# GNN edge phase: earlier first sorted group, the bf16 three-way split of A in four pieces interleaved with the loop, and the range checks moved into the sort's step list

A Trainium2 kernel in Tile, reviewed for correctness before it was run.

## The reference

~~~python
import numpy as np
import jax
import jax.numpy as jnp
def _softmax(x, axis=-1):
    return jax.nn.softmax(x, axis=axis)
def _gelu(x):
    return jax.nn.gelu(x, approximate=True)
def _silu(x):
    return jax.nn.silu(x)
def _sigmoid(x):
    return jax.nn.sigmoid(x)
def _layernorm(x, axis=-1, eps=1e-05):
    m = jnp.mean(x, axis=axis, keepdims=True)
    v = jnp.var(x, axis=axis, keepdims=True)
    return (x - m) / jnp.sqrt(v + eps)
def _scatter_add(tgt, idx, src, axis=0):
    return tgt.at[idx].add(src)
def _segment_sum(src, seg, n):
    return jax.ops.segment_sum(src, seg, n)
kernel_name = 'mk_gnn_resnorm_d1_gnn_r8_b32963'
def setup_inputs(seed: int=0):
    np.random.seed(seed)
    _w = jnp.asarray
    def _rec_inputs():
        import jax
        import jax.numpy as jnp
        _gk = jax.random.key(seed)
        x = -0.000202 + 1 * jax.random.normal(jax.random.fold_in(_gk, 1), (6250, 128), jnp.float32)
        src = jax.random.randint(jax.random.fold_in(_gk, 2), (100000,), 0, 6250, jnp.int32)
        dst = jax.random.randint(jax.random.fold_in(_gk, 3), (100000,), 0, 6250, jnp.int32)
        _o = jnp.argsort(dst, stable=True)
        src = src[_o]
        dst = dst[_o]
        edge_attr_4 = 0.000714719 + 1.00021 * jax.random.normal(jax.random.fold_in(_gk, 11), (100000, 4), jnp.float32)
        return (x, src, dst, edge_attr_4)
    x, src, dst, edge_attr_4 = _rec_inputs()
    def _L0_gnn_setup():
        import jax, jax.numpy as jnp
        import numpy as np
        N = 6250
        E = 100000
        H = 128
        ED = 4
        def layer_norm(x, g, b, eps=1e-05):
            mu = jnp.mean(x, axis=-1, keepdims=True)
            var = jnp.mean(jnp.square(x - mu), axis=-1, keepdims=True)
            return (x - mu) * jax.lax.rsqrt(var + eps) * g + b
        key = jax.random.key(seed)
        ks = jax.random.split(key, 12)
        def lin(k, fan_in, fan_out):
            bound = 1.0 / np.sqrt(fan_in)
            kw, kb = jax.random.split(k)
            W = jax.random.uniform(kw, (fan_in, fan_out), minval=-bound, maxval=bound, dtype=jnp.float32)
            b = jax.random.uniform(kb, (fan_out,), minval=-bound, maxval=bound, dtype=jnp.float32)
            return (W, b)
        node_features = jax.random.normal(ks[0], (N, H), dtype=jnp.float32)
        edge_index = jax.random.randint(ks[1], (2, E), 0, N, dtype=jnp.int32)
        edge_features = jax.random.normal(ks[2], (E, ED), dtype=jnp.float32)
        mW1, mb1 = lin(ks[3], 2 * H + ED, H)
        mW2, mb2 = lin(ks[4], H, H)
        uW1, ub1 = lin(ks[5], 2 * H, H)
        uW2, ub2 = lin(ks[6], H, H)
        ln_g = jnp.ones((H,), dtype=jnp.float32)
        ln_b = jnp.zeros((H,), dtype=jnp.float32)
        return {'node_features': node_features, 'edge_features': edge_features, 'mW1': mW1, 'mb1': mb1, 'mW2': mW2, 'mb2': mb2, 'uW1': uW1, 'ub1': ub1, 'uW2': uW2, 'ub2': ub2, 'ln_g': ln_g, 'ln_b': ln_b, 'edge_index': edge_index}
    _L0_gnn_all = _L0_gnn_setup()
    _L0_gnn_in = {k: v for k, v in _L0_gnn_all.items() if k in ('mW1', 'mb1', 'mW2', 'mb2', 'uW1', 'ub1', 'uW2', 'ub2', 'ln_g', 'ln_b')}
    del _L0_gnn_all
    return {'x': x, 'src': src, 'dst': dst, 'edge_attr_4': edge_attr_4, 'L0_gnn_mW1': _L0_gnn_in['mW1'], 'L0_gnn_mb1': _L0_gnn_in['mb1'], 'L0_gnn_mW2': _L0_gnn_in['mW2'], 'L0_gnn_mb2': _L0_gnn_in['mb2'], 'L0_gnn_uW1': _L0_gnn_in['uW1'], 'L0_gnn_ub1': _L0_gnn_in['ub1'], 'L0_gnn_uW2': _L0_gnn_in['uW2'], 'L0_gnn_ub2': _L0_gnn_in['ub2'], 'L0_gnn_ln_g': _L0_gnn_in['ln_g'], 'L0_gnn_ln_b': _L0_gnn_in['ln_b']}
def reference(x, src, dst, edge_attr_4, L0_gnn_mW1, L0_gnn_mb1, L0_gnn_mW2, L0_gnn_mb2, L0_gnn_uW1, L0_gnn_ub1, L0_gnn_uW2, L0_gnn_ub2, L0_gnn_ln_g, L0_gnn_ln_b):
    import jax
    import jax.numpy as jnp
    def _L0_gnn_ref(node_features, edge_features, mW1, mb1, mW2, mb2, uW1, ub1, uW2, ub2, ln_g, ln_b, edge_index):
        import jax, jax.numpy as jnp
        import numpy as np
        N = 6250
        E = 100000
        H = 128
        ED = 4
        def layer_norm(x, g, b, eps=1e-05):
            mu = jnp.mean(x, axis=-1, keepdims=True)
            var = jnp.mean(jnp.square(x - mu), axis=-1, keepdims=True)
            return (x - mu) * jax.lax.rsqrt(var + eps) * g + b
        src = edge_index[0]
        dst = edge_index[1]
        msg_in = jnp.concatenate([node_features[src], node_features[dst], edge_features], axis=1)
        h = jax.nn.silu(msg_in @ mW1 + mb1)
        messages = h @ mW2 + mb2
        aggregated = jax.ops.segment_sum(messages, dst, num_segments=N)
        upd_in = jnp.concatenate([node_features, aggregated], axis=1)
        u = jax.nn.silu(upd_in @ uW1 + ub1)
        updated = u @ uW2 + ub2
        return layer_norm(node_features + updated, ln_g, ln_b)
    edge_index = jnp.stack([src, dst])
    x = _layernorm(x + _L0_gnn_ref(x, edge_attr_4, L0_gnn_mW1, L0_gnn_mb1, L0_gnn_mW2, L0_gnn_mb2, L0_gnn_uW1, L0_gnn_ub1, L0_gnn_uW2, L0_gnn_ub2, L0_gnn_ln_g, L0_gnn_ln_b, edge_index), axis=-1)
    return x
~~~

## The kernel before

This version passed the check below.

Parts that the change does not touch are left out, as marked.

~~~python
from contextlib import ExitStack
from bisect import bisect_right
from math import ceil, floor, prod, sqrt
import concourse.bass as bass
import concourse.tile as tile
from concourse import mybir
from concourse.masks import make_identity
from concourse._compat import with_exitstack
F32 = mybir.dt.float32
I32 = mybir.dt.int32
F16 = mybir.dt.float16
BF16 = mybir.dt.bfloat16
AF = mybir.ActivationFunctionType
OP = mybir.AluOpType
AX = mybir.AxisListType
ENG = mybir.EngineType
PSUM = bass.MemoryType.PSUM
DRAM = bass.MemoryType.DRAM
P = 128
EPS = 1e-5
IN_RANGE = "indices of nodes, which the reference takes to be in range"
@with_exitstack
# ... lines 23 to 40 left out
):
    nc = tc.nc
    N, H = x.shape
    E, ED = edge_attr.shape
    assert H == P and mW1.shape[0] == 2 * H + ED
    NT = -(-N // P)
    NP = NT * P
    G = 8
    GE = G * P
    NG = -(-E // GE)
    assert NG <= P
    W = 80
    WS = 112
    NW = NP + W
    AW = 768
    K1 = W + ED
    RB = 14
    AHEAD = 4
    LEAD = 3
    PACE = 3.5
    NEAR = 2.5
    RAW = 5
    NM = 4
    NST = 3
    NC = 10
    EC = E // NC
    EQ = 80
    EJ = EC // EQ
    TI = -(-E // P)
    SQ = 112
    SK = NG * G // SQ
    assert NG % RB == 0 and EC * NC == E and EJ * EQ == EC and SQ * SK == NG * G
    BN = 4
    batches = [(BN * k, BN) for k in range(NT // BN - 1)]
    rest_t = NT - BN * len(batches)
    batches += [(NT - rest_t, rest_t - 2), (NT - 2, 2)]
    NB = len(batches)
    last = [G * k + G for k in range(NB - 2)] + [NG - 4, NG - 1]
    assert rest_t == 5 and last[NB - 3] == NG - 10
    Q0, QD, QN = 17, 5, 16
    by_sort = {Q0 + QD * q: q for q in range(QN)}
    listed = [g for g in range(NG) if g not in by_sort]
    R = QN * G
    SORTED = Q0 - 9
    S0 = 96
    HB = GE // 2
    SLACK = 400.0
    LISTS = 3
    assert R % 32 == 0 and W <= S0 and S0 + G * ED == P and listed[RAW] == RAW
    def turn_of(g):
        return listed.index(g)
# ... lines 92 to 95 left out
    def made_for(g):
        stage = stage_of(g - 4) - 1 if g in by_sort else turn_of(g) - LEAD
        return max(k for k in range(NB) if k < 2 or x_stage(k) + 2 < stage)
    def ahead(g, n):
        i = listed.index(g) + n
        return listed[i] if i < len(listed) else NG
    def window(b, half):
        def edge(node, sign):
            q = node * GE / N
            return q + sign * (sqrt(16 * max(q - q * q / GE, 0.0) + SLACK) + 1.5)
        lo = max(floor(edge(b * P, -1)), half * HB)
        hi = min(ceil(edge(min(b * P + P - 1, N - 1), 1)) + 1, half * HB + HB)
        return lo, hi
    consts = ctx.enter_context(tc.tile_pool(name="consts", bufs=1))
    dram = ctx.enter_context(tc.tile_pool(name="dram", bufs=1, space=DRAM))
    def groups(n, g):
        return [(i, min(g, n - i)) for i in range(0, n, g)]
    def tiles_of(g):
        return min(G, TI - g * G)
    def batch_of(g):
        return next(k for k in range(NB) if g <= last[k])
    def bcast(name, row):
        t = consts.tile([P, H], F32, name=name)
# ... lines 119 to 121 left out
    def counted(ins, to, share=1.0):
        work_at.append(work_at[-1] + share * max(P, prod(to.shape[1:])))
        product_at.append(ins)
    def matmul(to, *operands, share=1.0, **flags):
# ... lines 126 to 130 left out
    kept = edges.enter_context(tc.tile_pool(name="kept", bufs=1))
    gath = edges.enter_context(tc.tile_pool(name="gath", bufs=AHEAD + 2))
    work = edges.enter_context(tc.tile_pool(name="edge", bufs=2))
    node = edges.enter_context(tc.tile_pool(name="node", bufs=2))
    ps = edges.enter_context(tc.tile_pool(name="edge_ps", bufs=2, space=PSUM))
    ps1 = edges.enter_context(tc.tile_pool(name="one_ps", bufs=1, space=PSUM))
    start = ExitStack()
    first = start.enter_context(tc.tile_pool(name="first", bufs=1, side="right"))
    def wide():
        return ps.tile([P, G, P], F32, name="pre")
    def narrow():
        return ps1.tile([P, 2 * P], F32, name="pt")
    def bank():
        return ps1.tile([P, BN, P], F32, name="pn")
    src_l = first.tile([SQ, SK, P], I32, name="src_l")
# ... lines 146 to 148 left out
    w1 = consts.tile([P, 2, H], F32, name="w1")
    xs, xT = {}, {}
    def load_x(eng, k, pool, **kw):
        i0, n = batches[k]
        xs[k] = pool.tile([P, BN, H], F32, **kw)
        if i0 + n > nf:
            nc.vector.memset(xs[k][:, nf - i0, :], 0.0)
            eng.dma_start(xs[k][: N - nf * P, nf - i0, :], x[nf * P :])
        n = min(n, nf - i0)
        eng.dma_start(
            xs[k][:, :n, :], x[i0 * P : (i0 + n) * P].rearrange("(i p) c -> p i c", p=P)
        )
    def load_first(k):
        eng = nc.sync if k % 2 else nc.scalar
        if k < 2:
            load_x(eng, k, node, name="x", bufs=3)
        else:
            load_x(eng, k, first, name="xf", bufs=NX)
    load_first(0)
    load_first(1)
    nc.scalar.dma_start(w1, mW1[: 2 * H].rearrange("(s k) f -> k s f", k=P))
    NX = 8
    for k in range(2, 2 + NX):
        load_first(k)
    ident = consts.tile([P, P], F32, name="ident")
    make_identity(nc, ident)
    w_row_i = first.tile([P, W], I32, name="w_row_i")
    nc.gpsimd.iota(w_row_i, pattern=[[1, W]], base=0, channel_multiplier=0)
    p_row_i = first.tile([P, G], I32, name="p_row_i")
    nc.gpsimd.iota(p_row_i, pattern=[[P, G]], base=0, channel_multiplier=1)
    src_i = consts.tile([P, NG, G], I32, name="src_i")
    src_s = src_i.rearrange("c g i -> c (g i)")
    src_0 = first.tile([SQ, P], F32, name="src_0")
# ... lines 182 to 185 left out
    tab_a = dram.tile([NP, H], F32, name="tab_a")
    tab_b = dram.tile([NW, H], F32, name="tab_b")
    sd = dram.tile([4, QN * GE], F16, name="sd")
    ea_d = dram.tile([ED, NG * GE], F32, name="ea_d")
    rows, bases, near = {}, {}, {}
    paced, begun = [], {}
    def fetch(g):
        if g >= NG:
            return
        rows[g] = gath.tile([P, G, H], F32, name="ga")
        for i in range(tiles_of(g)):
            ins = nc.gpsimd.indirect_dma_start(
                out=rows[g][:, i, :],
                out_offset=None,
                in_=x if g < RAW else tab_a[:, :],
                in_offset=bass.IndirectOffsetOnAxis(ap=src_i[:, g, i : i + 1], axis=0),
            )
# ... lines 203 to 205 left out
    floor_i = first.tile([1, NG], I32, name="floor_i")
    ceil_i = first.tile([1, (NB + 1) * G], I32, name="ceil_i")
# ... lines 208 to 213 left out
    pos_i = first.tile([R, P], I32, name="pos_i")
# ... lines 215 to 218 left out
    dst_l = first.tile([P, GE], I32, name="dst_l")
    full, rest = divmod(E, GE)
    low = full // 32 * 32
    if rest:
        nc.vector.memset(dst_l[low:NG], N)
    nc.sync.dma_start(dst_l[:low], dst[: low * GE].rearrange("(p j) -> p j", j=GE))
    for k in range(low, full):
        nc.sync.dma_start(
            dst_l[k : k + 1], dst[k * GE : (k + 1) * GE].rearrange("(o j) -> o j", o=1)
# ... lines 228 to 233 left out
    w_row = ps1.tile([P, W], F32, name="w_row")
    A = kept.tile([P, NT, H], F32, name="A")
    nc.vector.tensor_copy(w_row, w_row_i)
    p_rows = consts.tile([P, G], F32, name="p_rows")
    nc.vector.tensor_copy(p_rows, p_row_i)
    p_col = p_rows[:, 0:1]
    p_less = consts.tile([P, G], F32, name="p_less")
    nc.vector.tensor_scalar(p_less, p_row_i, -1.0, None, op0=OP.mult)
    part_i = first.tile([P, 1], I32, name="part_i")
    nc.vector.tensor_scalar(part_i, p_row_i[:, 0:1], 2, None, op0=OP.logical_shift_right)
    part = consts.tile([P, 1], F32, name="part")
    nc.vector.tensor_scalar(part, part_i, -float(S0 // ED), None, op0=OP.add)
    ones = consts.tile([P, P], F32, name="ones")
    nc.vector.memset(ones, 1.0)
    eps = consts.tile([P, 1], F32, name="eps")
    nc.vector.memset(eps, EPS)
    zero = consts.tile([P, 1], F32, name="zero")
    nc.vector.memset(zero, 0.0)
    deg_s = []
    for k in range(3):
        deg_s.append(consts.tile([W, P], F32, name=f"deg_s{k}"))
        nc.vector.memset(deg_s[k], 0.0)
    def deg_at(g):
        s, i = divmod(g - 1, 4) if g else (-1, 0)
        return deg_s[(s + 1) % 3], 32 * i
    def deg_col(g):
        t, c = deg_at(g)
        return t[:, c : c + 1]
    rel = consts.tile([P, NG, G], F32, name="rel")
    base_p = consts.tile([P, NG], F32, name="base_p")
    base_i = consts.tile([1, NG], I32, name="base_i")
    off_i = consts.tile([1, NG], I32, name="off_i")
    bad_i = consts.tile([1, 1], I32, name="bad_i")
    rel_s = consts.tile([P, QN, G], F32, name="rel_s")
    apart = first.tile([R, 1], F32, name="apart")
    def to_row(col, n):
        pt = narrow()
        transpose(pt[0:1, :n], col, ident[:n, :n])
        return pt[0:1, :n]
    parts = {}
    def halves():
        return bank().rearrange("p i f -> p (i f)"), selected()
    def lists_1():
        base_c = first.tile([NG, 1], F32, name="base_c")
        nc.vector.tensor_copy(base_c, dst_l[:, 0:1])
        rel_n = first.tile([P, GE], F32, name="rel_n")[:NG]
        nc.vector.tensor_scalar(rel_n, dst_l, base_c, None, op0=OP.subtract)
        parts.update(base_c=base_c, rel_n=rel_n)
        nc.vector.memset(floor_i[:, 0:1], 0)
        nc.vector.memset(floor_i[:, last[NB - 2] + 1 :], batches[NB - 1][0] * P)
# ... lines 284 to 293 left out
    def lists_2():
        n = G // 2
        to = rel.rearrange("c g i -> c i g")
        for h, pt in enumerate(halves()):
            for i in range(n):
                at = (h * n + i) * P
                transpose(
                    pt[:, i * NG : (i + 1) * NG], parts["rel_n"][:, at : at + P], ident[:NG, :NG]
                )
            nc.vector.tensor_copy(
                to[:, h * n : h * n + n, :], pt[:, : n * NG].rearrange("c (i g) -> c i g", g=NG)
            )
        base_f = first.tile([1, NG], F32, name="base_f")
        nc.vector.tensor_copy(base_f, to_row(parts["base_c"], NG))
        parts["base_f"] = base_f
    def lists_3():
        base_f = parts["base_f"]
        p_b = narrow()
        matmul(p_b[:, :NG], ones[0:1, :], base_f, start=True, stop=True)
        nc.vector.tensor_scalar(base_p, p_b[:, :NG], p_col, None, op0=OP.add)
        off = first.tile([1, NG], F32, name="off")
        nc.vector.tensor_copy(off, floor_i)
        nc.vector.tensor_sub(off, base_f, off)
        nc.vector.tensor_scalar(off_i, off, 0.0, float(AW - W), op0=OP.max, op1=OP.min)
        lim = first.tile([1, NG], F32, name="lim")
        nc.vector.tensor_copy(lim, ceil_i[:, G // 2 : G // 2 + NG])
        nc.vector.tensor_tensor(base_i, base_f, lim, op=OP.min)
        parts.update(off=off, lim=lim)
    def rest_of_sources():
        src_n = first.tile([SQ, SK, P], F32, name="src_n")
# ... lines 324 to 327 left out
                transpose(pt[:, k * SQ : (k + 1) * SQ], src_n[:, k0 - 1 + k, :], ident[:SQ, :SQ])
            nc.vector.tensor_copy(src_s[:, k0 * SQ : (k0 + n) * SQ], pt[:, : n * SQ])
            k0 += n
    def checks(rel_n, base_f, off, lim, apart):
        far = first.tile([NG, 2], F32, name="far")
        nc.vector.tensor_reduce(far[:, 0:1], rel_n, AX.X, OP.max)
        nc.vector.tensor_reduce(far[:, 1:2], rel_n, AX.X, OP.min)
        mid = (W - 1) / 2
        nc.vector.tensor_scalar(far, far, -mid, None, op0=OP.add)
        nc.vector.tensor_mul(far, far, far)
        nc.vector.tensor_reduce(far[:, 0:1], far, AX.X, OP.max)
        worst = first.tile([1, 5], F32, name="worst")
        nc.vector.tensor_reduce(worst[:, 4:5], to_row(apart, R), AX.X, OP.max)
        nc.vector.tensor_scalar(worst[:, 4:5], worst[:, 4:5], -SLACK, None, op0=OP.add)
        nc.vector.tensor_reduce(worst[:, 0:1], to_row(far[:, 0:1], NG), AX.X, OP.max)
        nc.vector.tensor_scalar(worst[:, 0:1], worst[:, 0:1], -mid * mid, None, op0=OP.add)
        nc.vector.tensor_reduce(worst[:, 1:2], off, AX.X, OP.min)
        nc.vector.tensor_scalar(worst[:, 1:2], worst[:, 1:2], -1.0, None, op0=OP.mult)
        nc.vector.tensor_reduce(worst[:, 2:3], off, AX.X, OP.max)
        nc.vector.tensor_scalar(worst[:, 2:3], worst[:, 2:3], float(W - AW), None, op0=OP.add)
        nc.vector.tensor_sub(lim, base_f, lim)
        nc.vector.tensor_reduce(worst[:, 3:4], lim, AX.X, OP.max)
        nc.vector.tensor_reduce(worst[:, 0:1], worst, AX.X, OP.max)
        nc.vector.tensor_scalar(bad_i, worst[:, 0:1], 0.0, None, op0=OP.is_gt)
    turn = edges.enter_context(tc.tile_pool(name="turn", bufs=1))
    ea_l = {}
    def attributes(c):
        t = turn.tile([EQ, EJ * ED], F32, name="ea_l")
# ... lines 356 to 358 left out
    def attribute_rows(c):
        t = turn.tile([EQ, ED, EJ], F32, name="ea_t")
        nc.scalar.copy(t, ea_l.pop(c).rearrange("q (j d) -> q d j", d=ED))
        to = ea_d[:, c * EC : (c + 1) * EC]
        nc.scalar.dma_start(to.rearrange("d (q j) -> q d j", q=EQ), t)
    def destinations(g):
        near[g] = work.tile([P, GE], I32, name="near")[:W]
        n = min(GE, E - g * GE)
        if n < GE:
            nc.vector.memset(near[g][:, n:], N)
# ... lines 369 to 374 left out
    def turned_x(k, pt, pool, **kw):
# ... lines 376 to 378 left out
        xT[k] = pool.tile([P, BN * P], F32, **kw)
        nc.scalar.copy(xT[k][:, : n * P], pt[:, :n, :].rearrange("p i f -> p (i f)"))
    def product(k, part, pm):
        n = batches[k][1]
# ... lines 383 to 386 left out
    def make_b(k):
# ... lines 388 to 390 left out
        tb = node.tile([P, BN, H], F32, name="o")
# ... lines 392 to 398 left out
    def turned_first(k):
        pt = wide()
        if k < 2:
            turned_x(k, pt, node, name="xT", bufs=3)
        else:
            turned_x(k, pt, first, name="xT", bufs=2)
        return pt
# ... lines 406 to 423 left out
    for k in range(NM):
        mv.append(consts.tile([P, H], F32, name=f"mv{k}"))
# ... lines 426 to 428 left out
    def fill_ends():
        zeros = first.tile([W, H], F32, name="zeros")
        nc.vector.memset(zeros, 0.0)
        nc.sync.dma_start(tab_b[NP:NW], zeros)
        pad = first.tile([ED, NG * GE - E], F32, name="pad")
        nc.vector.memset(pad, 0.0)
        nc.sync.dma_start(ea_d[:, E:], pad)
    w2 = consts.tile([P, H], F32, name="w2")
    u1 = consts.tile([P, 2, H], F32, name="u1")
    u2 = consts.tile([P, H], F32, name="u2")
    mb2_row = consts.tile([1, H], F32, name="mb2_row")
    mb2_col = consts.tile([P, 1], F32, name="mb2_col")
    ub1_col = consts.tile([P, 1], F32, name="ub1_col")
    wc = consts.tile([P, H], F32, name="wc")
    bc_row = consts.tile([1, H], F32, name="bc_row")
    ub2_row = consts.tile([1, BN, H], F32, name="ub2_row")
# ... lines 445 to 457 left out
    def merged():
        pt = narrow()
        transpose(pt[:, :H], w2, ident)
        w2t = first.tile([P, H], F32, name="w2t")
        nc.scalar.copy(w2t, pt[:, :H])
        pw = narrow()
        matmul(pw[:, :H], w2t, u1[:, 1, :], start=True, stop=True)
        nc.scalar.copy(wc, pw[:, :H])
        pb = narrow()
        matmul(pb[0:1, :H], mb2_col, u1[:, 1, :], start=True, stop=True)
        nc.scalar.copy(bc_row, pb[0:1, :H])
    hbuf, stbuf = [], []
    for k in range(2):
        hbuf.append(kept.tile([P, G, H], F32, name=f"h{k}"))
    for k in range(NST):
        stbuf.append(consts.tile([P, GE], F32, name=f"st{k}"))
    ohbuf = []
    for k in range(NST + 1):
        ohbuf.append(kept.tile([P, G, WS], F32, name=f"oh{k}"))
# ... lines 477 to 503 left out
    def matrices(g):
# ... lines 505 to 507 left out
        nc.vector.tensor_scalar(
# ... lines 509 to 512 left out
            op0=OP.is_equal,
            op1=OP.add,
            accum_out=deg_col(g),
        )
# ... lines 517 to 523 left out
    def turned_rows(g):
# ... lines 525 to 528 left out
        xg[g] = first.tile([P, G, P], F32, name="xg", bufs=2)
        nc.scalar.copy(xg[g], px)
    def before_rows(g):
        if g >= NG:
# ... lines 533 to 545 left out
    def hidden(g):
# ... lines 547 to 554 left out
        s = rows.pop(g)
        for i in [slice(0, n)] if g < NG - 1 else [slice(0, n - 2), slice(n - 2, n)]:
            nc.vector.tensor_add(s[:, i], s[:, i], p[:, i])
            nc.scalar.activation(h[:, i], s[:, i], AF.Silu)
# ... lines 559 to 575 left out
    def open_batch(k):
        acc[k] = node.tile([P, AW], F32, name="acc")
        deg[k] = node.tile([1, AW], F32, name="deg")
# ... lines 579 to 586 left out
    def count(g, pt):
        k = batch_of(g)
        waiting.append(g)
        if g % 4 == 0 or g in last:
# ... lines 591 to 594 left out
            waiting.clear()
    def add(g, pt):
        k = batch_of(g)
        to = acc[k][:, bass.ds(offs[g], W)]
# ... lines 599 to 603 left out
    var = consts.tile([P, 2 * BN, 2], F32, name="var")
    nc.vector.memset(var, 1.0)
    pu, uT, y_sb, z_sb = {}, {}, {}, {}
    def moments(to, v, n):
        for i in range(n):
            st = node.tile([P, 6], F32, name="bn")
            nc.vector.bn_stats(st, v[:, i, :])
            nc.vector.bn_aggr(to[:, i, :], st)
    def node_x(k):
        n = batches[k][1]
        pu[k] = (bank().rearrange("p i f -> p (i f)") if k < NB - 1 else selected())[:, : n * P]
        matmul(pu[k], u1[:, 0, :], xT.pop(k)[:, : n * P], start=True, stop=False)
    def node_u(k):
# ... lines 617 to 623 left out
        uT[k] = node.tile([P, BN, P], F32, name="uT", bufs=1)
        nc.scalar.activation(uT[k][:, :n].rearrange("p i f -> p (i f)"), p, AF.Silu, bias=ub1_col)
    def node_y(k):
# ... lines 627 to 632 left out
        y_sb[k] = node.tile([P, BN, H], F32, name="y", bufs=1)
# ... lines 634 to 637 left out
    def with_b(k):
        n = batches[k][1]
        z_sb[k] = node.tile([P, BN, H], F32, name="z")
# ... lines 641 to 643 left out
    def inverse(lo, hi, k=None):
        r = node.tile([P, 2, 2 * BN], F32, name="r")
# ... lines 646 to 667 left out
    def node_z(k, r):
        n = batches[k][1]
        y, z = y_sb.pop(k), z_sb[k]
        for i in range(n):
            nc.vector.scalar_tensor_tensor(
                z[:, i, :], y[:, i, :], r[:, 0, i : i + 1], z[:, i, :], op0=OP.mult, op1=OP.add
            )
        moments(var[:, BN:], z, n)
    def node_o(k, r):
        i0, n = batches[k]
        o = node.tile([P, BN, H], F32, name="o")
        scaled(o, z_sb.pop(k), r, BN, n)
        m = min(i0 + n, nf) - i0
        if m > 0:
            eng = nc.scalar if k < NB - 1 else nc.sync
            eng.dma_start(out[i0 * P : (i0 + m) * P].rearrange("(i p) f -> p i f", p=P), o[:, :m])
        if i0 + n > nf:
# ... lines 685 to 704 left out
    def turned_lists():
        picked = first.tile([P, QN, G], F32, name="picked")
        nc.vector.tensor_copy(picked, src_i[:, Q0 : Q0 + QN * QD : QD, :])
        pt = narrow()
        transpose(pt[:R, :P], picked.rearrange("c q i -> c (q i)"), ident)
        again = first.tile([P, QN, G], F32, name="picked")
        nc.vector.tensor_copy(again, rel[:, Q0 : Q0 + QN * QD : QD, :])
        transpose(pt[:R, P:], again.rearrange("c q i -> c (q i)"), ident)
        return pt
    def sort_steps():
        src_q = first.tile([R, P], I32, name="src_q")
        rel_i = first.tile([R, P], I32, name="rel_i")
        sign = first.tile([R, 5], F32, name="sign")
        keys = first.tile([R, 2, P], F32, name="keys")
        rel_q = first.tile([R, P], F32, name="rel_back")
        natural = first.tile([R, P], F32, name="natural")
        def cut(t, d, u, turn=False):
            v = t.rearrange("p (a x b) -> p a x b", x=2, b=1 << d)[:, :, u]
            return v[:, :, ::-1] if turn else v
        def make():
            pt = turned_lists()
# ... lines 726 to 728 left out
            bit = first.tile([R, 3], I32, name="bit")
            for k in range(3):
# ... lines 731 to 733 left out
                )
            nc.vector.tensor_scalar(sign[:, :3], bit, 2.0, -1.0, op0=OP.mult, op1=OP.add)
            nc.vector.tensor_tensor(sign[:, 3:], sign[:, 0:2], sign[:, 1:3], op=OP.mult)
            nc.vector.tensor_scalar(src_q, pt[:R, :P], float(GE), None, op0=OP.add)
            nc.vector.tensor_copy(rel_i, pt[:R, P:])
            nc.vector.scalar_tensor_tensor(
# ... lines 740 to 747 left out
        def stage(d, turn, last):
            of = keys[:, at[0]]
            at[0] = 1 - at[0]
            to = natural if last else keys[:, at[0]]
            for u, op in ((0, OP.min), (1, OP.max)):
                nc.vector.tensor_tensor(cut(to, d, u), cut(of, d, 0), cut(of, d, 1, turn), op=op)
        def signed(s):
            nc.vector.tensor_scalar(natural, natural, sign[:, s : s + 1], None, op0=OP.mult)
        def across(x, turn):
            other = rel_q
            nc.vector.stream_shuffle(other, natural, [p ^ x for p in range(32)])
            nc.vector.scalar_tensor_tensor(
                natural, other[:, ::-1] if turn else other, -1.0, natural, op0=OP.mult, op1=OP.max
            )
        def plain():
            nc.vector.tensor_scalar(keys[:, at[0]], natural, sign[:, 0:1], None, op0=OP.mult)
        todo = [make]
        for level in range(1, 11):
            if level > 7:
# ... lines 767 to 769 left out
                for x, turn, k in plan:
                    todo.append(lambda c=k if s is None else 3 + k: signed(c))
                    s = k
                    todo.append(lambda x=x, turn=turn: across(x, turn))
                todo.append(plain)
            top = min(level, 7) - 1
            for d in range(top, -1, -1):
                turn = level <= 7 and d == top and d > 0
                last = level >= 7 and d == 0
                todo.append(lambda d=d, turn=turn, last=last: stage(d, turn, last))
        def spread():
            k = natural.bitcast(I32)
            U = first.tile([R, 4, P], I32, name="fields")
# ... lines 783 to 786 left out
            V = first.tile([R, 4, P], F16, name="fields16")
            nc.vector.tensor_copy(V, U)
            nc.sync.dma_start(sd.rearrange("f (p c) -> p f c", c=P), V)
            nc.vector.tensor_copy(rel_q, U[:, 3])
        def turned_back():
            pt = narrow()
            transpose(pt[:, :R], rel_q, ident[:R, :R])
            nc.vector.tensor_copy(rel_s.rearrange("c q i -> c (q i)"), pt[:, :R])
        def distance():
            node_i = first.tile([R, P], I32, name="node_i")
# ... lines 797 to 800 left out
            nc.vector.tensor_scalar(
                q, node_i, -float(GE), GE / N, op0=OP.add, op1=OP.mult
            )
            d = natural
            nc.vector.scalar_tensor_tensor(
                d, pos_i, -1.0 / P, q, op0=OP.mult, op1=OP.add
            )
            nc.vector.tensor_mul(d, d, d)
            s = rel_i.bitcast(F32)
            nc.vector.tensor_scalar(s, q, 16.0 / GE, -16.0, op0=OP.mult, op1=OP.add)
            nc.vector.tensor_mul(s, s, q)
            nc.vector.tensor_add(d, d, s)
            nc.vector.tensor_reduce(apart, d, AX.X, OP.max)
        return todo + [spread, distance], turned_back
    sel = []
    def prepare():
        pool = edges.enter_context(tc.tile_pool(name="sel", bufs=1, side="right"))
        t = {
            "O": lambda: pool.tile([P, G // 2, HB], BF16, name="O", bufs=3),
            "sc": lambda: pool.tile([P, 2, GE], F16, name="sc"),
            "ar": lambda: pool.tile([P, GE], F16, name="ar"),
            "h": lambda: pool.tile([P, G, H], F32, name="h_s"),
            "hT": lambda: pool.tile([P, HB], F32, name="hT", bufs=2),
        }
        t["Oc"] = pool.tile([P, GE], F32, name="Oc")
        t["st"] = pool.tile([P, GE], F32, name="st_s")
        t["mv"] = pool.tile([P, H], F32, name="mv_s")
        t["at"] = pool.tile([P, P], F32, name="at_s")
        nc.vector.memset(t["st"][S0 - 32 : S0], 0.0)
        nc.vector.memset(t["mv"][S0 - 32 : S0], 0.0)
        nc.vector.memset(t["at"][:, :S0], 0.0)
        t["low"] = pool.tile([P, NT, H], BF16, name="A_low")
        t["first"] = pool.tile([P, G + 1, 2, H], BF16, name="A_high")
        for i in range(G):
            nc.sync.dma_start(t["mv"][S0 + ED * i : S0 + ED * i + ED], mW1[2 * H :])
        sel.append(t)
    now = {}
    A_16 = A.rearrange("p i f -> p (i f)").bitcast(BF16).rearrange("p (i s f) -> p i s f", s=2, f=H)
    def parts_of(b):
        t = sel[0]
        upper = t["first"][:, b] if b < G + 1 else A_16[:, b - G - 1]
        return upper[:, 0], upper[:, 1], t["low"][:, b]
    def split(c):
        t = sel[0]
        b0 = c * G + min(c, 1)
        n = G + 1 if c == 0 else G
        upper = t["first"] if c == 0 else A_16[:, b0 - G - 1 :]
        a = A[:, b0 : b0 + n]
        nc.scalar.copy(upper[:, :n, 0], a)
        nc.vector.tensor_sub(a, a, upper[:, :n, 0])
        nc.scalar.copy(upper[:, :n, 1], a)
        nc.vector.tensor_sub(t["low"][:, b0 : b0 + n], a, upper[:, :n, 1])
    def load_sorted(g):
        t, q = sel[0], by_sort[g]
        cols = slice(q * GE, (q + 1) * GE)
        need_bases(g)
# ... lines 857 to 868 left out
    def sorted_matrices(g):
        t = sel[0]
        nc.vector.tensor_scalar(
            t["st"][:W],
# ... lines 873 to 875 left out
            op0=OP.is_equal,
            op1=OP.add,
            accum_out=deg_col(g),
        )
        nc.vector.tensor_scalar(t["Oc"], now["sc"][:, 1], p_col, None, op0=OP.is_equal)
    def picks(c):
        half, r0 = c // 2, c % 2 * (G // 2)
        O = sel[0]["O"]()
        key = now["sc"][:, 0, half * HB : (half + 1) * HB]
        for j in range(G // 2):
            r = r0 + j
            if j < 2:
                nc.vector.tensor_scalar(
                    O[:, j], key, p_rows[:, r : r + 1], None, op0=OP.is_equal
                )
            else:
                nc.scalar.activation(O[:, j], key, AF.Square, bias=p_less[:, r : r + 1])
        nc.scalar.activation(O[:, 2:], O[:, 2:], AF.Relu, bias=ones[:, 0:1], scale=-1.0)
        now[c] = O
    def selected():
        return ps1.tile([P, HB], F32, name="po")
    def attribute_part(half):
        t = sel[0]
        cols = slice(half * HB, (half + 1) * HB)
        px = bank().rearrange("p i f -> p (i f)")
# ... lines 901 to 905 left out
    def begin_half(half):
        t = sel[0]
        now["po"] = selected()
        matmul(
            now["po"], t["mv"], t["st"][:, half * HB : (half + 1) * HB], start=True, stop=False
        )
    def select(c):
        half, r0 = c // 2, c % 2 * (G // 2)
        O, po = now.pop(c), now["po"]
        todo = []
        for b in range(NT):
            if r0 <= b % G < r0 + G // 2:
                lo, hi = window(b, half)
                if lo < hi:
                    todo.append((b, lo - half * HB, hi - half * HB))
        for i, (b, lo, hi) in enumerate(todo):
            for a in parts_of(b):
                last_one = c % 2 == 1 and i == len(todo) - 1 and a.tensor is sel[0]["low"].tensor
                matmul(
                    po[:, lo:hi], a, O[:, b % G - r0, lo:hi],
                    start=False, stop=last_one, share=1 / 3,
                )
    def sorted_hidden(half):
        now["hT", half] = sel[0]["hT"]()
        nc.scalar.activation(now["hT", half], now.pop("po"), AF.Silu)
    def turned_hidden(g, half):
        if half == 0:
            h_s[g] = sel[0]["h"]()
        px = bank().rearrange("p i f -> p (i f)")
        hT = now.pop(("hT", half))
        for i in range(G // 2):
            transpose(px[:, i * P : (i + 1) * P], hT[:, i * P : (i + 1) * P], ident)
        nc.scalar.copy(
            h_s[g][:, half * G // 2 : (half + 1) * G // 2].rearrange("p i f -> p (i f)"), px
        )
# ... lines 941 to 956 left out
    def sorted_before(j):
        for k in by_sort:
            if stage_of(k) == j:
                add(k, sums(k))
        for k in by_sort:
            d = stage_of(k) - j
# ... lines 963 to 988 left out
    def tables():
# ... lines 990 to 996 left out
        for k in range(NB):
# ... lines 998 to 1010 left out
            elif k >= LISTS:
                if not steps:
                    steps, turned_back = sort_steps()
                for step in steps[:3]:
                    step()
                steps = steps[3:]
        return steps, turned_back
    todo, turned_back = tables()
    tables_end = work_at[-1]
    open_batch(0)
# ... lines 1021 to 1028 left out
    for j, g in enumerate(listed):
# ... lines 1030 to 1033 left out
            merged()
        if g == SORTED:
            turned_back()
            checks(parts["rel_n"], parts["base_f"], parts["off"], parts["lim"], apart)
            start.close()
            prepare()
        if SORTED <= g < SORTED + 6:
            split(g - SORTED)
        for c in range(1, NC):
            at = stage_of(max(1, c * EC // GE - 9))
            if j == at:
                attributes(c)
# ... lines 1046 to 1052 left out
            turned_rows(g + 2)
        load(ahead(g, LEAD))
        matrices(ahead(g, 2))
        if g < SORTED:
            n = -(-len(todo) // (SORTED - g))
            for step in todo[:n]:
                step()
            todo = todo[n:]
        if g == last[NB - 2] + 1:
            node_y(NB - 2)
# ... lines 1063 to 1069 left out
            with_b(NB - 1)
            node_x(NB - 1)
        sorted_before(j)
        add(g, sums(g))
        sorted_behind(j)
        node_stage(j)
        if g == last[NB - 2]:
# ... lines 1077 to 1080 left out
    junk = node.tile([P, 1], F32, name="junk", bufs=1)
# ... lines 1082 to 1086 left out
    node_o(k, inverse(BN, BN + n))
    knots = [g for g in listed if g <= Q0 + 1 or g - 1 in by_sort or g > max(by_sort)]
    turns = [turn_of(g) for g in knots]
    for ins, g, i in paced:
        t = turn_of(g) + i / G
        t -= (PACE if g < NG - 2 else PACE - 1) + NEAR * max(0.0, 1 - (t - RAW - 1) / (2 * RAW))
        if g < RAW:
            until = tables_end * (G * g + i - 2) / (RAW * G - 2)
        else:
            k = bisect_right(turns, t) - 1
            share = (t - turns[k]) / (turns[k + 1] - turns[k])
            until = begun[knots[k]] + share * (begun[knots[k + 1]] - begun[knots[k]])
        tc.add_manual_dep(
# ... lines 1100 to 1106 left out
    def update(pool, acc, deg, x_sb, xT):
        with ExitStack() as nodes:
            keep = nodes.enter_context(tc.tile_pool(name=f"keep{pool}", bufs=1))
            work = nodes.enter_context(tc.tile_pool(name=f"node{pool}", bufs=2))
            ps = nodes.enter_context(tc.tile_pool(name=f"node_ps{pool}", bufs=2, space=PSUM))
            y = keep.tile([P, NT, H], F32, name="y")
            mv = keep.tile([P, NT, 2], F32, name="mv")
            BG = 4
            def moments(dst_mv, v):
                st = work.tile([P, 6], F32, name="st")
                nc.vector.bn_stats(st, v)
                nc.vector.bn_aggr(dst_mv, st)
            for i0, n in groups(NT, BG):
                cols = slice(i0 * P, (i0 + n) * P)
                ps_a = ps.tile([P, BG * P], F32, name="ps_a")
                nc.tensor.matmul(ps_a[:, : n * P], w2, acc[:, cols], start=True, stop=False)
                nc.tensor.matmul(ps_a[:, : n * P], mb2_row, deg[:, cols], start=False, stop=True)
                aT = work.tile([P, BG * P], F32, name="aT")
                nc.vector.tensor_copy(aT[:, : n * P], ps_a[:, : n * P])
                ps_u = ps.tile([P, BG * P], F32, name="ps_u")
# ... lines 1127 to 1130 left out
                uT = work.tile([P, BG, P], F32, name="uT")
# ... lines 1132 to 1134 left out
                ps_y = ps.tile([P, BG, H], F32, name="ps_y")
                for i in range(n):
                    nc.tensor.matmul(ps_y[:, i, :], uT[:, i, :], u2, start=True, stop=True)
                xu = work.tile([P, BG, H], F32, name="xu")
# ... lines 1139 to 1144 left out
            def inv_std(m, n):
                r = work.tile([P, 2, n], F32, name="r")
# ... lines 1147 to 1152 left out
            def store(tile_, i0, n):
                m = min(i0 + n, nf) - i0
                if m > 0:
                    nc.sync.dma_start(
# ... lines 1157 to 1161 left out
            BO = 7
            for i0, n in groups(NT, BO):
                cols = slice(i0, i0 + n)
                wide = lambda t: t[:, None, :].to_broadcast([P, n, H])
                xb = work.tile([P, BO, H], F32, name="xb")
                nc.gpsimd.tensor_add(xb[:, :n], x_sb[:, cols, :], wide(b_b))
                r = inv_std(mv[:, cols, :], n)
                z = work.tile([P, BO, H], F32, name="z")
# ... lines 1170 to 1179 left out
                mz = work.tile([P, BO, 2], F32, name="mz")
# ... lines 1181 to 1183 left out
                o = work.tile([P, BO, H], F32, name="o")
# ... lines 1185 to 1195 left out
    with tc.If(bad > 0):
        with tc.tile_pool(name="all", bufs=1) as whole:
            x_sb = whole.tile([P, NT, H], F32, name="x_sb")
# ... lines 1199 to 1202 left out
            acc_all = whole.tile([P, NW], F32, name="acc_all")
            deg_all = whole.tile([1, NW], F32, name="deg_all")
# ... lines 1205 to 1207 left out
            xT_all = whole.tile([P, NP], F32, name="xT_all")
            with tc.tile_pool(name="turned", bufs=2, space=PSUM) as turned:
                for i in range(NT):
                    pt = turned.tile([P, P], F32, name="pt")
# ... lines 1212 to 1214 left out
def general(tc, tab_a, tab_b, src_i, rel, base_p, ea_d, p_col, ident, mW1, acc, deg):
    nc = tc.nc
    NP, H = tab_a.shape
    _, NG, G = src_i.shape
    ED = ea_d.shape[0]
    GE = G * P
    WR = 144
    SPARE = NP
    NA = NP + P
    with ExitStack() as es:
        dram = es.enter_context(tc.tile_pool(name="g_dram", bufs=1, space=DRAM))
        keep = es.enter_context(tc.tile_pool(name="g_keep", bufs=1))
        ps = es.enter_context(tc.tile_pool(name="g_ps", bufs=1, space=PSUM))
        sums = dram.tile([NA, WR], F32, name="sums")
        zeros = keep.tile([P, WR], F32, name="zeros")
# ... lines 1230 to 1232 left out
        below = keep.tile([P, P], F32, name="below")
        col_i = keep.tile([P, P], I32, name="col_i")
        nc.gpsimd.iota(col_i, pattern=[[1, P]], base=0, channel_multiplier=-1)
        nc.vector.tensor_scalar(below, col_i, 0.0, None, op0=OP.is_lt)
        spare = keep.tile([P, 1], F32, name="spare")
        nc.vector.tensor_scalar(spare, p_col, float(SPARE), None, op0=OP.add)
        we = keep.tile([ED, H], F32, name="we")
        nc.sync.dma_start(we, mW1[2 * H :])
        dst_f = keep.tile([P, NG, G], F32, name="dst_f")
        base_b = keep.tile([P, NG], F32, name="base_b")
        nc.vector.tensor_scalar(base_b, base_p, p_col, None, op0=OP.subtract)
        nc.vector.tensor_tensor(
            dst_f, rel, base_b[:, :, None].to_broadcast([P, NG, G]), op=OP.add
        )
        h = keep.tile([P, G, WR], F32, name="h")
        nc.vector.memset(h[:, :, H:], 0.0)
        nc.vector.memset(h[:, :, H : H + 1], 1.0)
        with tc.For_i(0, NG, 1) as g:
            src_g = keep.tile([P, G], I32, name="src_g")
            nc.vector.tensor_copy(src_g, src_i[:, bass.ds(g, 1), :].rearrange("p g i -> p (g i)"))
            dst_g = keep.tile([P, G], F32, name="dst_g")
            nc.vector.tensor_copy(dst_g, dst_f[:, bass.ds(g, 1), :].rearrange("p g i -> p (g i)"))
            dst_gi = keep.tile([P, G], I32, name="dst_gi")
            nc.vector.tensor_copy(dst_gi, dst_g)
            ea_g = keep.tile([ED, GE], F32, name="ea_g")
            nc.sync.dma_start(ea_g, ea_d[:, bass.ds(g * GE, GE)])
            ga = keep.tile([P, G, H], F32, name="ga")
            gb = keep.tile([P, G, H], F32, name="gb")
# ... lines 1261 to 1268 left out
            pre = ps.tile([P, G, H], F32, name="pre")
# ... lines 1270 to 1273 left out
            s = keep.tile([P, G, H], F32, name="s")
# ... lines 1275 to 1277 left out
            for i in range(G):
                d = dst_g[:, i : i + 1]
                pd = ps.tile([P, P], F32, name="pd")
                nc.tensor.transpose(pd, d.to_broadcast([P, P]), ident)
                same = keep.tile([P, P], F32, name="same")
                nc.vector.tensor_tensor(same, pd, d.to_broadcast([P, P]), op=OP.is_equal)
                before = keep.tile([P, P], F32, name="before")
                nc.vector.tensor_mul(before, same, below)
                n_before = keep.tile([P, 1], F32, name="n_before")
                nc.vector.tensor_reduce(n_before, before, AX.X, OP.add)
                shift = keep.tile([P, 1], F32, name="shift")
# ... lines 1289 to 1292 left out
                row = keep.tile([P, 1], I32, name="row")
                nc.vector.tensor_add(row, shift, d)
                ph = ps.tile([P, WR], F32, name="ph")
                nc.tensor.matmul(ph, same, h[:, i, :], start=True, stop=True)
                hs = keep.tile([P, WR], F32, name="hs")
# ... lines 1298 to 1305 left out
        for i in range(NP // P):
            part = keep.tile([P, WR], F32, name="part")
            nc.sync.dma_start(part, sums[i * P : (i + 1) * P])
            p_s = ps.tile([P, P], F32, name="p_s")
            nc.tensor.transpose(p_s, part[:, :H], ident)
            nc.vector.tensor_copy(acc[:, i * P : (i + 1) * P], p_s)
            p_d = ps.tile([1, P], F32, name="p_d")
            nc.tensor.transpose(p_d, part[:, H : H + 1], ident)
            nc.vector.tensor_copy(deg[:, i * P : (i + 1) * P], p_d)
_INS = [
# ... lines 1316 to 1320 left out
_OUTS = [((6250, 128), "float32")]
def kernel(**inputs):
# ... lines 1323 to 1329 left out
    for name in _INS:
        a = _np.ascontiguousarray(inputs[name])
        arrays[f"in_{name}_dram"] = a
        args.append(nc.dram_tensor(f"in_{name}_dram", a.shape, _mybir.dt.from_np(a.dtype), kind="ExternalInput").ap())
    for i, (shape, dtype) in enumerate(_OUTS):
        dt = _mybir.dt.from_np(_np.dtype(dtype))
        args.append(nc.dram_tensor(f"out_{i}_dram", shape, dt, kind="ExternalOutput").ap())
# ... lines 1337 to 1342 left out
~~~

## The change

The change starts the sorted groups two groups earlier (`Q0` 17 to 15) while the hand-over from the `first` pool to the `sel` pool stays at group 8. The split of `A` into three bf16 parts now takes four pieces of about 12 blocks instead of six of 8. Each piece is cut into high, middle and low steps placed at different points of one loop iteration, so that ScalarE and VectorE work spreads out. The range checks that ran in one burst at group 8 become four steps at the end of the sort's step list.

~~~diff
--- before.py
+++ after.py
@@ -76,16 +76,17 @@
     batches += [(NT - rest_t, rest_t - 2), (NT - 2, 2)]
     NB = len(batches)
     last = [G * k + G for k in range(NB - 2)] + [NG - 4, NG - 1]
     assert rest_t == 5 and last[NB - 3] == NG - 10
-    Q0, QD, QN = 17, 5, 16
+    Q0, QD, QN = 15, 5, 16
     by_sort = {Q0 + QD * q: q for q in range(QN)}
     listed = [g for g in range(NG) if g not in by_sort]
     R = QN * G
-    SORTED = Q0 - 9
+    SORTED = Q0 - 7
     S0 = 96
     HB = GE // 2
     SLACK = 400.0
+    AC = NT // 4
     LISTS = 3
     assert R % 32 == 0 and W <= S0 and S0 + G * ED == P and listed[RAW] == RAW
     def turn_of(g):
         return listed.index(g)
@@ -327,27 +328,33 @@
             for k in range(n):
                 transpose(pt[:, k * SQ : (k + 1) * SQ], src_n[:, k0 - 1 + k, :], ident[:SQ, :SQ])
             nc.vector.tensor_copy(src_s[:, k0 * SQ : (k0 + n) * SQ], pt[:, : n * SQ])
             k0 += n
-    def checks(rel_n, base_f, off, lim, apart):
-        far = first.tile([NG, 2], F32, name="far")
-        nc.vector.tensor_reduce(far[:, 0:1], rel_n, AX.X, OP.max)
-        nc.vector.tensor_reduce(far[:, 1:2], rel_n, AX.X, OP.min)
-        mid = (W - 1) / 2
+    mid = (W - 1) / 2
+    def check_1():
+        parts["far"] = first.tile([NG, 2], F32, name="far")
+        nc.vector.tensor_reduce(parts["far"][:, 0:1], parts["rel_n"], AX.X, OP.max)
+    def check_2():
+        far = parts["far"]
+        nc.vector.tensor_reduce(far[:, 1:2], parts["rel_n"], AX.X, OP.min)
         nc.vector.tensor_scalar(far, far, -mid, None, op0=OP.add)
         nc.vector.tensor_mul(far, far, far)
         nc.vector.tensor_reduce(far[:, 0:1], far, AX.X, OP.max)
-        worst = first.tile([1, 5], F32, name="worst")
-        nc.vector.tensor_reduce(worst[:, 4:5], to_row(apart, R), AX.X, OP.max)
-        nc.vector.tensor_scalar(worst[:, 4:5], worst[:, 4:5], -SLACK, None, op0=OP.add)
-        nc.vector.tensor_reduce(worst[:, 0:1], to_row(far[:, 0:1], NG), AX.X, OP.max)
-        nc.vector.tensor_scalar(worst[:, 0:1], worst[:, 0:1], -mid * mid, None, op0=OP.add)
+    def check_3():
+        off, lim = parts["off"], parts["lim"]
+        worst = parts["worst"] = first.tile([1, 5], F32, name="worst")
         nc.vector.tensor_reduce(worst[:, 1:2], off, AX.X, OP.min)
         nc.vector.tensor_scalar(worst[:, 1:2], worst[:, 1:2], -1.0, None, op0=OP.mult)
         nc.vector.tensor_reduce(worst[:, 2:3], off, AX.X, OP.max)
         nc.vector.tensor_scalar(worst[:, 2:3], worst[:, 2:3], float(W - AW), None, op0=OP.add)
-        nc.vector.tensor_sub(lim, base_f, lim)
+        nc.vector.tensor_sub(lim, parts["base_f"], lim)
         nc.vector.tensor_reduce(worst[:, 3:4], lim, AX.X, OP.max)
+    def check_4():
+        worst = parts["worst"]
+        nc.vector.tensor_reduce(worst[:, 4:5], to_row(apart, R), AX.X, OP.max)
+        nc.vector.tensor_scalar(worst[:, 4:5], worst[:, 4:5], -SLACK, None, op0=OP.add)
+        nc.vector.tensor_reduce(worst[:, 0:1], to_row(parts["far"][:, 0:1], NG), AX.X, OP.max)
+        nc.vector.tensor_scalar(worst[:, 0:1], worst[:, 0:1], -mid * mid, None, op0=OP.add)
         nc.vector.tensor_reduce(worst[:, 0:1], worst, AX.X, OP.max)
         nc.vector.tensor_scalar(bad_i, worst[:, 0:1], 0.0, None, op0=OP.is_gt)
     turn = edges.enter_context(tc.tile_pool(name="turn", bufs=1))
     ea_l = {}
@@ -810,9 +817,9 @@
             nc.vector.tensor_scalar(s, q, 16.0 / GE, -16.0, op0=OP.mult, op1=OP.add)
             nc.vector.tensor_mul(s, s, q)
             nc.vector.tensor_add(d, d, s)
             nc.vector.tensor_reduce(apart, d, AX.X, OP.max)
-        return todo + [spread, distance], turned_back
+        return todo + [spread, distance, check_1, check_2, check_3, check_4], turned_back
     sel = []
     def prepare():
         pool = edges.enter_context(tc.tile_pool(name="sel", bufs=1, side="right"))
         t = {
@@ -829,28 +836,33 @@
         nc.vector.memset(t["st"][S0 - 32 : S0], 0.0)
         nc.vector.memset(t["mv"][S0 - 32 : S0], 0.0)
         nc.vector.memset(t["at"][:, :S0], 0.0)
         t["low"] = pool.tile([P, NT, H], BF16, name="A_low")
-        t["first"] = pool.tile([P, G + 1, 2, H], BF16, name="A_high")
+        t["first"] = pool.tile([P, AC + 1, 2, H], BF16, name="A_high")
         for i in range(G):
             nc.sync.dma_start(t["mv"][S0 + ED * i : S0 + ED * i + ED], mW1[2 * H :])
         sel.append(t)
     now = {}
     A_16 = A.rearrange("p i f -> p (i f)").bitcast(BF16).rearrange("p (i s f) -> p i s f", s=2, f=H)
     def parts_of(b):
         t = sel[0]
-        upper = t["first"][:, b] if b < G + 1 else A_16[:, b - G - 1]
+        upper = t["first"][:, b] if b < AC + 1 else A_16[:, b - AC - 1]
         return upper[:, 0], upper[:, 1], t["low"][:, b]
-    def split(c):
-        t = sel[0]
-        b0 = c * G + min(c, 1)
-        n = G + 1 if c == 0 else G
-        upper = t["first"] if c == 0 else A_16[:, b0 - G - 1 :]
-        a = A[:, b0 : b0 + n]
-        nc.scalar.copy(upper[:, :n, 0], a)
-        nc.vector.tensor_sub(a, a, upper[:, :n, 0])
-        nc.scalar.copy(upper[:, :n, 1], a)
-        nc.vector.tensor_sub(t["low"][:, b0 : b0 + n], a, upper[:, :n, 1])
+    def piece(c):
+        b0 = c * AC + min(c, 1)
+        n = AC if c else AC + 1
+        upper = sel[0]["first"] if c == 0 else A_16[:, b0 - AC - 1 : b0 - 1]
+        return A[:, b0 : b0 + n], upper, sel[0]["low"][:, b0 : b0 + n]
+    def split_high(c):
+        a, upper, _ = piece(c)
+        nc.scalar.copy(upper[:, :, 0], a)
+    def split_middle(c):
+        a, upper, _ = piece(c)
+        nc.vector.tensor_sub(a, a, upper[:, :, 0])
+        nc.scalar.copy(upper[:, :, 1], a)
+    def split_low(c):
+        a, upper, low = piece(c)
+        nc.vector.tensor_sub(low, a, upper[:, :, 1])
     def load_sorted(g):
         t, q = sel[0], by_sort[g]
         cols = slice(q * GE, (q + 1) * GE)
         need_bases(g)
@@ -1033,13 +1045,13 @@
         if g == 5:
             merged()
         if g == SORTED:
             turned_back()
-            checks(parts["rel_n"], parts["base_f"], parts["off"], parts["lim"], apart)
             start.close()
             prepare()
-        if SORTED <= g < SORTED + 6:
-            split(g - SORTED)
+        pieces = [g - SORTED] if 0 <= g - SORTED < 4 else []
+        for c in pieces:
+            split_high(c)
         for c in range(1, NC):
             at = stage_of(max(1, c * EC // GE - 9))
             if j == at:
                 attributes(c)
@@ -1052,8 +1064,10 @@
         if g + 2 < RAW:
             turned_rows(g + 2)
         load(ahead(g, LEAD))
         matrices(ahead(g, 2))
+        for c in pieces:
+            split_middle(c)
         if g < SORTED:
             n = -(-len(todo) // (SORTED - g))
             for step in todo[:n]:
                 step()
@@ -1069,8 +1083,10 @@
         if g == NG - 1:
             with_b(NB - 1)
             node_x(NB - 1)
         sorted_before(j)
+        for c in pieces:
+            split_low(c)
         add(g, sums(g))
         sorted_behind(j)
         node_stage(j)
         if g == last[NB - 2]:
~~~

## The check

The check is the build for the chip, then a run in the instruction-level simulator with its race detector on. The run must end, and the outputs must be finite and agree with the reference within bounds. The ways it can end:

A. it passes
B. a data race: two accesses to the same memory (SBUF, PSUM or DRAM) that nothing orders, a PSUM bank conflict among them
C. a semaphore race: a wait that different increments can meet, or an increment or clear that is not ordered with a wait and can change what the wait sees
D. deadlock or hang: instructions wait on each other for ever, whether the build finds the cycle, the simulator stops, or the run times out
E. NaN or inf turns up in an output or on the way
F. wrong values: finite, but they differ from the reference by more than the check allows
G. a read of memory that was never written or still holds another tile's data, or an access out of bounds
H. the build refuses the kernel: no space, an operand or instruction that the hardware rules do not allow, or a check of the builder such as low-precision accumulation
I. the chip stops the program with an error

## The review, before the run

Sizes: NT = 49, NG = 98, NB = 13, AC = 12. `SORTED` is 17-9 = 8 before and 15-7 = 8 after.

**Split coverage and aliasing.** The pieces cover blocks 0..12, 13..24, 25..36 and 37..48, which is all 49. The upper halves of pieces 1, 2 and 3 go to `A_16[:, b0 - AC - 1 : b0 - 1]`, that is blocks 0..11, 12..23 and 24..35 of `A`. Each target lies in blocks whose `split_low` ran in an earlier iteration, and none overlaps the piece's own source. `parts_of` uses the same `AC + 1` boundary. Tile sees the overlaps because `A_16` is a view of `A`.

**Split against first use (least trusted place).** `split_low(3)` at g = 11 now comes after `sorted_before(j)`. The old last piece was finished at the start of its iteration. The adds put `stage_of(15)` at turn 15, so g = 11 is four stages before it, as g = 13 was for group 17.
- If `select(0)` runs in `sorted_before` at that stage, it needs only half 0.
- `window(27, 0)` gives q = 566 and lo = 498, so block 27 is included. `window(28, 0)` gives lo = 519, above 512, so block 28 is not.
- Half 0 therefore needs only pieces 0 to 2, which are complete at g = 10. Piece 3 is needed only for half 1.
- A half-1 select at that stage, or a half-0 select one stage earlier, would read `A_low` unwritten. `made_for` places the load five stages ahead, which makes both unlikely. The schedule itself is not shown.

**Preparation.** `load_sorted` needs `sel[0]`, which is made at stage 8. Its stage for group 15 is `stage_of(11) - 1` = 10.

**SBUF space.** `A_high` grows from 4608 to 6656 bytes per partition, so `sel` is about 55,040 bytes. `first` uses the same right side and holds at least about 57,000 (`xf` 16,384, `xg` 8,192, `dst_l` and `rel_n` 4,096 each, `xT` 4,096, and so on). It fits beside the same left-side pools, so `sel` does too.

**Checks.** `n = -(-len(todo) // (SORTED - g))` empties the list by g = 7, before `start.close()`. `apart` is written by `distance`, which precedes the checks in the list. `off` and `lim` come from `lists_3`, and `base_f` from `lists_2`. `lim` is overwritten only after `base_i` has used it. All five columns of `worst` and both columns of `far` are written before they are reduced. `to_row` takes the single `pt` bank and each result is consumed at once.

**New sorted set 15, 20, ..., 90.**
- The slice 15:95:5 has 16 elements. 94 to 97 stay listed.
- Sorted groups that end a batch (40, 80) replace 32 and 72. Those that begin one (25, 65) replace 17 and 57.
- Edge attributes: `load_sorted` reads a sorted group's rows straight from `edge_attr`, not from `ea_d`, so the stages of the chunks put no condition on groups 30 and 40.
- `tab_b`: for group 20, `made_for` would count batch 3 only with `x_stage(3)` at most `turn_of(11)`; it is 13 against 11, so `made_for(20)` is 2. Old group 52 set the same offset for batch 7, `turn_of(43)`.
- A sorted group on an `RB` boundary (70) replaces 42, so base values are held no longer than before.
- `deg_s`: group 45 uses the tile last read at the count of group 36, well before its write.

**PSUM and pacing.** No new bank is used: 4 for `pre`, and one each for `pt`, `pn`, `po` and `w_row`, make eight. Batch-against-sorted alignments repeat classes the old schedule had. The gather edges keep about 3.5 turns of distance, with individual knots up to group 16, so no cycle appears.

**Numerics.** The three-part split is unchanged. The `SLACK` test on newly chosen groups fails with a chance near 0.5 %, and then the general path recomputes the result.

Chances: A 0.86, B 0.02, C 0.01, D 0.03, E 0.01, F 0.02, G 0.03, H 0.02, I 0.00.

Forecast: A

## The result

The version passed the check. It also gave the right result on a Trainium2 chip.

## An earlier try

An earlier version of this change produced NaN or inf:

~~~text
NonfiniteError: A_265 has 90 nan elements, 0.06866455078125%
~~~

From that version to this one:

~~~diff
--- before.py
+++ after.py
@@ -79,19 +79,19 @@
     assert rest_t == 5 and last[NB - 3] == NG - 10
     Q0, QD, QN = 15, 5, 16
     by_sort = {Q0 + QD * q: q for q in range(QN)}
     listed = [g for g in range(NG) if g not in by_sort]
     R = QN * G
     SORTED = Q0 - 7
     S0 = 96
     HB = GE // 2
     SLACK = 400.0
-    SPLIT = ((0, 1), (1, 3), (3, 5), (5, 6))
+    AC = NT // 4
     LISTS = 3
     assert R % 32 == 0 and W <= S0 and S0 + G * ED == P and listed[RAW] == RAW
     def turn_of(g):
         return listed.index(g)
     def stage_of(g):
         return next((j for j, l in enumerate(listed) if l >= g), len(listed))
     def x_stage(k):
         return stage_of(G * k - G - LEAD)
     def made_for(g):
@@ -831,32 +831,32 @@
         }
         t["Oc"] = pool.tile([P, GE], F32, name="Oc")
         t["st"] = pool.tile([P, GE], F32, name="st_s")
         t["mv"] = pool.tile([P, H], F32, name="mv_s")
         t["at"] = pool.tile([P, P], F32, name="at_s")
         nc.vector.memset(t["st"][S0 - 32 : S0], 0.0)
         nc.vector.memset(t["mv"][S0 - 32 : S0], 0.0)
         nc.vector.memset(t["at"][:, :S0], 0.0)
         t["low"] = pool.tile([P, NT, H], BF16, name="A_low")
-        t["first"] = pool.tile([P, G + 1, 2, H], BF16, name="A_high")
+        t["first"] = pool.tile([P, AC + 1, 2, H], BF16, name="A_high")
         for i in range(G):
             nc.sync.dma_start(t["mv"][S0 + ED * i : S0 + ED * i + ED], mW1[2 * H :])
         sel.append(t)
     now = {}
     A_16 = A.rearrange("p i f -> p (i f)").bitcast(BF16).rearrange("p (i s f) -> p i s f", s=2, f=H)
     def parts_of(b):
         t = sel[0]
-        upper = t["first"][:, b] if b < G + 1 else A_16[:, b - G - 1]
+        upper = t["first"][:, b] if b < AC + 1 else A_16[:, b - AC - 1]
         return upper[:, 0], upper[:, 1], t["low"][:, b]
     def piece(c):
-        b0 = c * G + min(c, 1)
-        n = G if c else G + 1
-        upper = sel[0]["first"] if c == 0 else A_16[:, b0 - G - 1 : b0 - 1]
+        b0 = c * AC + min(c, 1)
+        n = AC if c else AC + 1
+        upper = sel[0]["first"] if c == 0 else A_16[:, b0 - AC - 1 : b0 - 1]
         return A[:, b0 : b0 + n], upper, sel[0]["low"][:, b0 : b0 + n]
     def split_high(c):
         a, upper, _ = piece(c)
         nc.scalar.copy(upper[:, :, 0], a)
     def split_middle(c):
         a, upper, _ = piece(c)
         nc.vector.tensor_sub(a, a, upper[:, :, 0])
         nc.scalar.copy(upper[:, :, 1], a)
     def split_low(c):
@@ -1042,19 +1042,19 @@
         begun[g] = work_at[-1]
         if g == 2:
             weights()
         if g == 5:
             merged()
         if g == SORTED:
             turned_back()
             start.close()
             prepare()
-        pieces = range(*SPLIT[g - SORTED]) if 0 <= g - SORTED < len(SPLIT) else ()
+        pieces = [g - SORTED] if 0 <= g - SORTED < 4 else []
         for c in pieces:
             split_high(c)
         for c in range(1, NC):
             at = stage_of(max(1, c * EC // GE - 9))
             if j == at:
                 attributes(c)
             if j == at + 1:
                 attribute_rows(c)
         sorted_ahead(j)
~~~

## Which parts matter

Each of these was run through the same check:

- the change without its part at lines 80 to 84 (from `Q0, QD, QN = 17, 5, 16`) of the kernel before: passed the check

## Why

The earlier try decides what is fragile here: which blocks of `A` a piece overwrites while another piece's source or residual still sits in them.

**Where the upper parts go.** `A_16` is a bf16 view of `A`. Its half 0 of block i is the first 64 fp32 columns of block i of `A`, and half 1 is the last 64. For c > 0, `piece` has b0 = 12c + 1, so it reads blocks 12c+1 to 12c+12 and writes blocks 12(c-1) to 12c-1 through `A_16[:, b0 - AC - 1 : b0 - 1]`.
- Piece 1 reads 13..24 and writes 0..11, which piece 0 (0..12) has finished with.
- Piece 2 reads 25..36 and writes 12..23, finished by pieces 0 and 1.
- Piece 3 reads 37..48 and writes 24..35, finished by pieces 1 and 2.

A target is therefore free only once the previous piece's `split_low` has run. `pieces = [g - SORTED] if 0 <= g - SORTED < 4 else []` gives one piece per trip, so that step lies one trip earlier in code order. Tile's tracking keeps that order, since both names are views of one tile.

**How the earlier try broke.** It used pieces of G = 8 blocks (nine in the first) and put two in one trip: at g = 9, pieces 1 and 2, from `(1, 3)`, and at g = 10, pieces 3 and 4. All `split_high` calls of a trip come before any `split_middle`.
- `split_high(2)` wrote half 0 of blocks 8..15 while blocks 9..15 still held the untouched source of piece 1.
- `split_middle(1)` then read those bf16 pairs as fp32 and wrote fp32 differences back over them.
- `split_middle(2)` read these bytes as bf16 high parts. The low half of an fp32 word can have any exponent field, NaN included.

The tool counts 90 NaN as 0.06866455078125 %, which is 90 of 131072 = 128 x 8 x 128, the size of one eight-block piece. The name `A_265` suits the read of blocks 8..15 through `A_16`, a view of `A`, in `split_middle(2)`. This chain is worked out from the code; no run isolates it. No reordering is needed: the code order itself was wrong, so tracking could not help. The old `split` was safe because it did high, middle and low of one piece before the next.

**Ready in time.** Four pieces from `SORTED` = 8 end at g = 11, four before group 15. The old six from 8 ended at 13, four before group 17. The run without lines 80 to 84 keeps the four pieces with the first sorted group back at 17 and passes, so the split does not depend on the earlier start. Six single pieces with `Q0` = 15 would leave only two trips; not run.

**Boundary.** `t["first"]`, `parts_of` and `piece` all use `AC + 1` = 13, and 13 + 3 x 12 = 49 = NT. A leftover `G + 1` in `parts_of` would pick the wrong parts; in `t["first"]` it would make the tile shorter than piece 0. Neither was run.

**Checks.** `n = -(-len(todo) // (SORTED - g))` takes the whole remaining list at g = 7, so all four checks run before `start.close()` at g = 8. They stand after `distance`, which writes `apart`. `lim` is overwritten only after `base_i` was formed from it.

**Space.** `A_high` grows from 4608 to 6656 bytes per partition, and the build accepted it.

Not settled: the exact element that turned NaN, how much margin the four trips leave, and whether any run took the branch `with tc.If(bad > 0)`.

## On a chip

The result states that this version also gave the right answer on a Trainium2 chip, so for the inputs of that run the simulator pass is confirmed there. Other inputs and the `bad > 0` branch on a chip rest on nothing shown.

## The review in hindsight

The forecast was right. The deciding step was "Each target lies in blocks whose `split_low` ran in an earlier iteration, and none overlaps the piece's own source", with the block ranges written out. The earlier try fails exactly that condition, because its second and third trips each held two pieces.

The review named a different place as least trusted, "Split against first use". It ended there with a half-0 argument and an admission that the schedule is not shown. The evidence points at the overlap instead: it rests on the one-piece rule in the `pieces` line, and the review did not say that two pieces in one trip would break it.

Two smaller claims were given with little or no working: the "near 0.5 %" chance for the `SLACK` test, and that pacing shows "no cycle". Neither affected the outcome.

## What to carry to other kernels

When a step that works in place is cut into phases and the phases of several pieces are interleaved, list for each piece the blocks it reads and the blocks it overwrites, and check that every overwritten block has had its last phase earlier in code order. Dependency tracking keeps the written order of conflicting accesses and cannot repair an order that is itself wrong. A percentage in a tool message can be turned back into an element count, which may identify the operand.
